# A change to a kernel

A Trainium2 kernel in raw Bass. Each change is traced through the code before it is run; then its result is given, and at the end why.

## The inputs

From the reference program:

~~~python
kernel_name = 'mk_adj_resnorm_d1_adj_r2_d5c88d'
_drawn_inputs = setup_inputs
def setup_inputs(seed: int=0):
    np.random.seed(seed)
    _w = jnp.asarray
    def _rec_inputs():
        import jax
        import jax.numpy as jnp
        _gk = jax.random.key(seed)
        x = -0.0005207 + 1.001 * jax.random.normal(jax.random.fold_in(_gk, 1), (2048, 256), jnp.float32)
        _a = jax.random.bernoulli(jax.random.fold_in(_gk, 2), 0.00390625, (2048, 2048))
        _a = jnp.logical_or(_a, jnp.swapaxes(_a, -1, -2))
        _a = jnp.logical_or(_a, jnp.eye(2048, dtype=bool))
        adj = _a.astype(jnp.int32)
        return (x, adj)
    x, adj = _rec_inputs()
    def _L0_gnn_setup():
        import jax, jax.numpy as jnp
        import numpy as np
        N = 2048
        STATE_DIM = 256
        OUTPUT_DIM = 256
        N_STEPS = 5
        W_STD = 0.02
        def _lin_params(key, out_dim, in_dim):
            W = jax.random.normal(key, (out_dim, in_dim), dtype=jnp.float32) * W_STD
            b = jnp.zeros((out_dim,), dtype=jnp.float32)
            return (W, b)
        key = jax.random.key(seed)
        ks = jax.random.split(key, 10)
        prop_state = jax.random.normal(ks[0], (N, STATE_DIM), dtype=jnp.float32)
        A = jax.random.randint(ks[1], (N, N), 0, 2, dtype=jnp.int64)
        in_W, in_b = _lin_params(ks[2], STATE_DIM, STATE_DIM)
        out_W, out_b = _lin_params(ks[3], STATE_DIM, STATE_DIM)
        r_W, r_b = _lin_params(ks[4], STATE_DIM, 3 * STATE_DIM)
        z_W, z_b = _lin_params(ks[5], STATE_DIM, 3 * STATE_DIM)
        h_W, h_b = _lin_params(ks[6], STATE_DIM, 3 * STATE_DIM)
        o1_W, o1_b = _lin_params(ks[7], STATE_DIM, STATE_DIM)
        o2_W, o2_b = _lin_params(ks[8], OUTPUT_DIM, STATE_DIM)
        return {'prop_state': prop_state, 'A': A, 'in_W': in_W, 'in_b': in_b, 'out_W': out_W, 'out_b': out_b, 'r_W': r_W, 'r_b': r_b, 'z_W': z_W, 'z_b': z_b, 'h_W': h_W, 'h_b': h_b, 'o1_W': o1_W, 'o1_b': o1_b, 'o2_W': o2_W, 'o2_b': o2_b}
    _L0_gnn_all = _L0_gnn_setup()
    _L0_gnn_in = {k: v for k, v in _L0_gnn_all.items() if k in ('in_W', 'in_b', 'out_W', 'out_b', 'r_W', 'r_b', 'z_W', 'z_b', 'h_W', 'h_b', 'o1_W', 'o1_b', 'o2_W', 'o2_b')}
    del _L0_gnn_all
    return {'x': x, 'adj': adj, 'L0_gnn_in_W': _L0_gnn_in['in_W'], 'L0_gnn_in_b': _L0_gnn_in['in_b'], 'L0_gnn_out_W': _L0_gnn_in['out_W'], 'L0_gnn_out_b': _L0_gnn_in['out_b'], 'L0_gnn_r_W': _L0_gnn_in['r_W'], 'L0_gnn_r_b': _L0_gnn_in['r_b'], 'L0_gnn_z_W': _L0_gnn_in['z_W'], 'L0_gnn_z_b': _L0_gnn_in['z_b'], 'L0_gnn_h_W': _L0_gnn_in['h_W'], 'L0_gnn_h_b': _L0_gnn_in['h_b'], 'L0_gnn_o1_W': _L0_gnn_in['o1_W'], 'L0_gnn_o1_b': _L0_gnn_in['o1_b'], 'L0_gnn_o2_W': _L0_gnn_in['o2_W'], 'L0_gnn_o2_b': _L0_gnn_in['o2_b']}
def setup_inputs(seed=0):
    import zlib
    import numpy as np
    out = dict(_drawn_inputs(seed))
    spreads = {'L0_gnn_in_b': (0.0, 0.298),
     'L0_gnn_out_b': (0.0, 0.1),
     'L0_gnn_r_b': (0.0, 2.0),
     'L0_gnn_z_b': (0.0, 2.0),
     'L0_gnn_h_b': (0.0, 0.8),
     'L0_gnn_o1_b': (0.0, 0.1),
     'L0_gnn_o2_b': (0.0, 0.1)}
    factors = {'L0_gnn_r_W': 200.0}
    for name, (base, spread) in spreads.items():
        noise = np.random.default_rng([zlib.crc32(name.encode()), seed]).standard_normal(out[name].shape)
        drawn = base * np.exp(spread * noise) if base else spread * noise
        out[name] = jnp.asarray(drawn.astype(out[name].dtype))
    for name, factor in factors.items():
        out[name] = (out[name] * factor).astype(out[name].dtype)
    return out
~~~

## The kernel

This version passes the check below. Parts that the changes do not touch are left out, as marked.

~~~python
from contextlib import ExitStack
import concourse.bass as bass
from concourse import mybir
F32 = mybir.dt.float32
F32R = mybir.dt.float32r
I32 = mybir.dt.int32
U32 = mybir.dt.uint32
U16 = mybir.dt.uint16
U8 = mybir.dt.uint8
ALU = mybir.AluOpType
ACT = mybir.ActivationFunctionType
P = 128
CW = 512
EPS = 1e-5
N_STEPS = 5
MISMATCHES = 1 << 23
def wait(eng, sem, value):
    if not isinstance(value, int) or value > 0:
        eng.wait_ge(sem, value)
def fast_path(nc, block, flag, flag_ready, y_stored, x, adj, in_W, in_b, out_W, out_b, r_W, r_b, z_W, z_b, h_W, h_b,
              o1_W, o1_b, o2_W, o2_b, out):
    N, D = x.shape
    NB, NC, DB = N // P, N // CW, D // P
    BC = CW // P
    NG = 3
    R, Z, H = range(NG)
    HI, LO = range(2)
    NP = NB // 2
    RING, STAGES = 4, 3
    LEAD = RING
    LAST = N_STEPS - 1
    WARM_UP = 7
    S_GATE = NC * NG * DB
# ... lines 34 to 40 stand in the diff
            return ctx.enter_context(nc.sbuf_tensor(name, shape, dt))
        def sem(name):
            return ctx.enter_context(nc.semaphore(name))
        ident = sb("ident", [P, P])
        ones = sb("ones", [P, P])
        eps = sb("eps", [P, 1])
        ones_r = sb("ones_r", [P, P], F32R)
        rows = sb("rows", [P, 2, NB, D], F32R)
        stateT = sb("stateT", [P, DB, N])
# ... lines 50 to 60 left out
        gates = work[:, 0:6, :].rearrange("p (g e) w -> p g e w", g=NG)
# ... lines 62 to 75 left out
        above = sb("above", [P, NC * NP])
# ... lines 77 to 80 left out
        early = stateT[:, :, :].rearrange("p d n -> p (d n)")
# ... lines 82 to 97 left out
        PACK = 8
        NPK = NB // PACK
        N_PACKS = 2 * NPK * (PACK - 1)
        flat_stage = stage[:, :, :, :].rearrange("p s a w -> p (s a w)")
        pack_rows = flat_stage[:, 0:NPK * N // 4].bitcast(U32).rearrange("p (g w) -> p g w", g=NPK)
        pack_cols = flat_stage[:, NPK * N // 4:2 * NPK * N // 4].bitcast(U32).rearrange("p (b g w) -> p b g w", b=NB, g=NPK)
        rows_u8 = flat_stage[:, 0:NPK * N // 4].bitcast(U8).rearrange("p (g c w) -> p g c w", g=NPK, c=NC)
        cols_u8 = flat_stage[:, NPK * N // 4:2 * NPK * N // 4].bitcast(U8).rearrange("p (b g w) -> p b g w", b=NB, g=NPK)
        pack_f = flat_stage[:, 2 * NPK * N // 4:2 * NPK * N // 4 + 2 * CW].bitcast(F32).rearrange("p (n w) -> p n w", n=2)
        y = a8[:, 0:2, :, :].rearrange("p c b w -> p (c b w)").bitcast(F32).rearrange("p (b d) -> p b d", d=D)
        x_res = [r.rearrange("p (b d) -> p b d", d=D) for r in [res[:, c, :] for c in range(NC - 1)] + [deg_sum[:, :].bitcast(F32)]]
        fin_c = [[rows[:, part, :, :].rearrange("p b d -> p (b d)")[:, c * DB * CW:(c + 1) * DB * CW]
# ... lines 110 to 115 stand in the diff
        def turn_bank(k, h):
            return t_bank if h == 0 else u_bank[2] if k == NC - 1 else u_bank[0]
        out_bank = [bank[2:4], bank[4:6], bank[6:8], bank[2:4]]
        stage_loaded = [sem(f"f_stage_loaded{i}") for i in range(len(staged))]
        x_loaded = sem("f_x_loaded")
        io_b_loaded = sem("f_io_b_loaded")
        b_loaded = sem("f_b_loaded")
        o2_b_loaded = sem("f_o2_b_loaded")
        w_loaded = [sem(f"f_w_loaded{g}") for g in range(NG)]
# ... lines 125 to 147 left out
        pair_used = sem("f_pair_used")
        check_done = sem("f_check_done")
        check_read = sem("f_check_read")
        degree_read = sem("f_degree_read")
        agg_done = sem("f_agg_done")
        u_hi = sem("f_u_hi")
        u_lo = sem("f_u_lo")
        u_used = sem("f_u_used")
        st_hi = sem("f_st_hi")
        st_lo = sem("f_st_lo")
        gate_done = sem("f_gate_done")
        gate_read = sem("f_gate_read")
        gate_act = sem("f_gate_act")
        rs_ready = sem("f_rs_ready")
# ... lines 162 to 167 stand in the diff
        chain = sem("f_chain")
        odd_link = sem("f_odd_link")
        odd_ready = sem("f_odd_ready")
        odd_done = sem("f_odd_done")
        hid_done = sem("f_hid_done")
        hid_act = sem("f_hid_act")
        hid_hi = sem("f_hid_hi")
        hid_lo = sem("f_hid_lo")
        hid_lo_pool = sem("f_hid_lo_pool")
# ... lines 177 to 201 left out
        def prep_bank(n):
            return bank[(n + 8 - N_PREP % 8) % 8]
        out_v = out.rearrange("(b p) d -> p b d", p=P)
        x_v = x.rearrange("(b p) d -> p b d", p=P)
        adj_v = adj.rearrange("(j p) i -> p j i", p=P)
        BATCHES = [(0, NB - 2 * BC), (NB - 2 * BC, NB - BC), (NB - BC, NB)]
        BY_DVE = [NB - 6, NB - 4, NB - 2]
        BY_POOL = [2, 5, 9]
        starts = [c * BC for c in range(NC)] + [NB - BC // 2, NB]
# ... lines 211 to 216 stand in the diff
                    for n, w in enumerate((in_W, out_W)):
                        sp.dma_start(lin_raw[:, n], w.rearrange("(b p) k -> p b k", p=P)).then_inc(lin_loaded, 16)
            sp.dma_start(x_raw, x_v).then_inc(x_loaded, 16)
            for n, w in enumerate((o1_W, o2_W)):
                sp.dma_start(o_raw[:, n], w.rearrange("(b p) k -> p b k", p=P)).then_inc(o_loaded, 16)
# ... lines 222 to 237 stand in the diff
                wait(sp, y_pool, pool_blocks)
                sp.wait_ge(y_act, b - dve_blocks - pool_blocks)
                sp.dma_start(out_v[:, a:b, :], y[:, a:b, :]).then_inc(y_stored, 16)
        @block.gpsimd
        def _(pool):
            nc.gpsimd.memset(ident[:, :], 0.0).then_inc(zeroed, 1)
            nc.gpsimd.memset(ones[:, :], 1.0).then_inc(const_ready, 1)
            nc.gpsimd.memset(eps[:, :], EPS).then_inc(const_ready, 1)
            pool.wait_ge(zeroed, 1)
# ... lines 247 to 252 left out
            for c in range(NC):
                pool.wait_ge(pair_stored, (c + 1) * NP)
                pool.wait_ge(pair_ready, IN_SUMS + 1)
                wait(pool, deg_part_ready, c)
                for level, w in enumerate(TREE):
                    src = words[:, c, :] if level == 0 else deg_sum[:, :]
                    wait(pool, byte_sum, n)
# ... lines 260 to 263 left out
            for b in range(NB // 2):
                pool.wait_ge(pair_ready, S_PAIR + 8 * (b + 1))
# ... lines 266 to 268 left out
            def low(out_, in_, hi_, s):
                nc.gpsimd.tensor_tensor(out_, in_, hi_.bitcast(F32), ALU.subtract).then_inc(s, 1)
            def split_hidden(c):
                pool.wait_ge(hid_hi, (c + 1) * DB)
                low(hid_c[c % 2][LO][:, 1, :], stateT[:, 1, c * CW:(c + 1) * CW], hid_c[c % 2][HI][:, 1, :], hid_lo_pool)
            split_hidden(1)
            c, e = NC - 1, 1
            old = stateT[:, e, c * CW:(c + 1) * CW]
            pool.wait_ge(gate_act, N_STEPS * S_GATE)
            nc.gpsimd.tensor_tensor(tmp[:, e, :], gates[:, H, e, :], old, ALU.subtract).then_inc(pool_chain, 1)
            pool.wait_ge(pool_chain, 1)
            nc.gpsimd.tensor_tensor(tmp[:, e, :], tmp[:, e, :], gates[:, Z, e, :], ALU.mult).then_inc(pool_chain, 1)
# ... lines 281 to 283 left out
            low(fin_c[c][LO][:, e, :], old, fin_c[c][HI][:, e, :], fin_lo_pool)
# ... lines 285 to 290 left out
        @block.tensor
        def _(pe):
            def three(out_, wh, wl, vh, vl, first, last):
                nc.tensor.matmul(out_, wh, vh, start=first, stop=False)
                nc.tensor.matmul(out_, wh, vl, start=False, stop=False)
                return nc.tensor.matmul(out_, wl, vh, start=False, stop=last)
            def check_turn(n):
                pe.wait_ge(pack_f_ready, n + 1)
                wait(pe, check_read, n)
                for b in range(BC):
                    last = nc.tensor.transpose(t_bank[:, b * P:(b + 1) * P], pack_f[:, n % 2, b * P:(b + 1) * P], ident[:, :])
# ... lines 302 to 315 stand in the diff
                        last = nc.tensor.transpose(turn_bank(k, h)[:, (j * DB + d) * P:(j * DB + d + 1) * P],
                                                   stateT[:, d, b * P:(b + 1) * P], ident[:, :])
                last.then_inc(turn_done, 1)
            def aggregate(t, c, first=False):
# ... lines 320 to 327 stand in the diff
                        if p == 4:
                            turn(t - 1, NC - 1, 0)
                        if p == 5:
                            turn(t - 1, NC - 1, 1)
                        pe.wait_ge(row_lo, (t - 1) * S_TWO + p + 1)
                    if c == 0 and first:
                        pe.wait_ge(x_split, p // 2 + 1)
                    for jj in range(2):
                        j = 2 * p + jj
                        for d in range(DB):
                            for part in (HI, LO):
                                last = nc.tensor.matmul(u_bank[2 * (c % 2) + d][:, :], rows[:, part, j, d * P:(d + 1) * P],
                                                        ring[:, p % RING, jj, :], start=(j == 0 and part == HI),
                                                        stop=(j == NB - 1 and part == LO))
                            if j == NB - 1 and d == 0:
                                last.then_inc(agg_done, 1)
                    last.then_inc(pair_used, 1)
            def gate_chunk(t, c, first=False, last_step=False):
                if first:
                    if c == 0:
                        pe.wait_ge(x_read, NC * DB)
                    degrees(c)
                pe.wait_ge(st_lo, t * S_TWO + (c + 1) * TWO)
                for s in range(2 * DB):
# ... lines 352 to 359 stand in the diff
                        count_odd()
                    if s == 0:
                        pe.wait_ge(u_lo, t * S_TWO + (c + 1) * TWO)
                    fold_part(g_bank[s % 3], g, e, False).then_inc(gate_done, 1)
                for e in range(DB):
                    s = 2 * DB + e
                    wait(pe, gate_read, t * S_GATE + c * GATE + s - 2)
                    last = fold_part(g_bank[s % 3], H, e, True)
                last.then_inc(u_used, 1)
                if last_step and c == NC - 1:
                    hidden(1)
                pe.wait_ge(rs_lo, t * S_TWO + (c + 1) * TWO)
                for e in range(DB):
                    own_part(g_bank[(2 * DB + e) % 3], H, e, rs_c, True).then_inc(gate_done, 1)
            def own_part(b, g, e, v, last=False):
                for k in range(DB):
                    m = three(b[:, :], own[:, HI, k, g, e * P:(e + 1) * P], own[:, LO, k, g, e * P:(e + 1) * P],
                              v[:, HI, k, :], v[:, LO, k, :], k == 0 and not last, k == DB - 1 and last)
                return m
            def fold_part(b, g, e, first):
                for k in range(DB):
                    m = three(b[:, :], fold[:, HI, k, g, e * P:(e + 1) * P], fold[:, LO, k, g, e * P:(e + 1) * P],
                              u_c[:, HI, k, :], u_c[:, LO, k, :], k == 0 and first, k == DB - 1 and not first)
# ... lines 383 to 400 left out
            def prepare():
                for n, (kind, g) in enumerate(PREP):
                    b_ = prep_bank(n)
                    wait(pe, prep_read, n - 7)
                    if kind == "fold":
# ... lines 406 to 412 left out
                    else:
                        if kind == 0:
                            pe.wait_ge(w_loaded[g], 16)
                        if (kind, g) == ("o", 0):
                            pe.wait_ge(o_loaded, 32)
                        raw = o_raw[:, g] if kind == "o" else gate_raw[g]
                        first_block = {0: 0, 1: DB, "own": 2 * DB, "o": 0}[kind]
                        for k in range(DB):
                            for b in range(DB):
                                kk = first_block + k
                                last = nc.tensor.transpose(b_[:, (k * DB + b) * P:(k * DB + b + 1) * P],
                                                           raw[:, b, kk * P:(kk + 1) * P], ident[:, :])
# ... lines 425 to 428 left out
            def hidden(c):
# ... lines 430 to 435 left out
                for e in range(DB):
                    wait(pe, hid_act, (c - 1) * DB + e + 1)
                    for k in range(DB):
                        last = three(u_bank[e][:, :], o_w[:, HI, 0, k, e * P:(e + 1) * P], o_w[:, LO, 0, k, e * P:(e + 1) * P],
                                     v[HI][:, k, :], v[LO][:, k, :], k == 0, k == DB - 1)
                    last.then_inc(hid_done, 1)
            def output(c):
                pe.wait_ge(hid_lo, DB + c)
                wait(pe, hid_lo_pool, c)
# ... lines 445 to 449 left out
                for b in range(BC):
                    for k in range(DB):
                        last = three(out_bank[c][b // 2][:, b % 2 * D:(b % 2 + 1) * D],
                                     v[HI][:, k, b * P:(b + 1) * P], v[LO][:, k, b * P:(b + 1) * P],
                                     o_w[:, HI, 1, k, :], o_w[:, LO, 1, k, :], k == 0, k == DB - 1)
# ... lines 455 to 463 left out
            with pe.Fori(1, LAST) as t:
                step(t)
            aggregate(LAST, 0)
            aggregate(LAST, 1)
            for c in range(NC):
                gate_chunk(LAST, c, last_step=True)
                if c + 2 < NC:
                    aggregate(LAST, c + 2)
# ... lines 472 to 479 left out
        @block.scalar
        def _(act):
            def high(out_, in_, s):
                nc.scalar.activation(out_, in_, ACT.Copy).then_inc(s, 1)
            def expand_staged(c, p):
                q = c * NP + p
                wait(act, pair_used, q + 1 - RING)
                slot, loads = slot_of(q)
                act.wait_ge(stage_loaded[slot], 16 * loads)
                high(ring[:, p % RING], staged[slot], pair_ready)
            def split_u(t, c, d):
                if d == 0:
                    act.wait_ge(agg_done, t * NC + c + 1)
                else:
                    act.wait_ge(pair_used, t * S_PAIR + (c + 1) * NP)
                wait(act, u_used, t * NC + c)
                high(u_c[:, HI, d, :], u_bank[2 * (c % 2) + d][:, :], u_hi)
            def split_state(t, c, e):
                if not (isinstance(t, int) and t == 0):
                    act.wait_ge(state_new, (t - 1) * S_TWO + c * TWO + e + 1)
# ... lines 500 to 508 stand in the diff
                nc.scalar.activation(gates[:, g, e, :], gates[:, g, e, :], ACT.Tanh if g == H else ACT.Sigmoid,
                                     bias=bias[:, g, e:e + 1]).then_inc(gate_act, 1)
            def rs_high(t, c, e):
                wait(act, gate_done, t * S_GATE + c * GATE)
                act.wait_ge(rs_ready, t * S_TWO + c * TWO + e + 1)
                high(rs_c[:, HI, e, :], tmp[:, e, :], rs_hi)
            def gate_chunk(t, c, first, last):
# ... lines 516 to 523 stand in the diff
                    if last and (c, s) in FINAL_AT:
                        final_split(FINAL_AT[c, s])
                    if s < DB:
                        continue
                    if first and c + 2 < NC and s < 2 * DB:
                        expand_staged(c + 2, 2 * (s - DB))
                        expand_staged(c + 2, 2 * (s - DB) + 1)
                    if c == NC - 2 and s == 2 * DB - 1:
                        if first:
                            degree_part(NC - 1)
                        for e in range(DB):
                            split_state(t, NC - 1, e)
                        for d in range(DB):
                            split_u(t, NC - 1, d)
                    if last and (c, s) == (NC - 2, GATE - 1):
# ... lines 539 to 544 stand in the diff
                high(deg_part[:, :], deg_sum[:, 0:TREE[-1]].bitcast(U8), deg_part_ready)
            def final_split(c):
                for e in range(DB):
                    if (c, e) == (NC - 1, 1):
                        act.wait_ge(state_new_pool, 1)
                    else:
                        act.wait_ge(state_new, LAST * S_TWO + c * TWO + e + 1)
                    high(fin_c[c][HI][:, e, :], stateT[:, e, c * CW:(c + 1) * CW], fin_hi)
            def hidden(c):
                hid = stateT[:, :, c * CW:(c + 1) * CW]
                for e in range(DB):
                    act.wait_ge(hid_done, c * DB + e + 1)
                    nc.scalar.activation(hid[:, e, :], u_bank[e][:, :], ACT.Tanh, bias=bias[:, NG, e:e + 1]).then_inc(hid_act, 1)
                for e in range(DB):
                    act.wait_ge(hid_act, c * DB + e + 1)
                    wait(act, o_done, (c - 1) * (BC // 2))
                    high(hid_c[c % 2][HI][:, e, :], hid[:, e, :], hid_hi)
# ... lines 562 to 569 left out
            def step(t, first=False, last=False):
                if first:
                    for m in range(DB):
                        turned_x(m)
                    for m in range(2, NC):
                        x_high(m)
                    for p in range(DB, NP):
                        expand_staged(0, p)
                        turned_x(p)
                    act.wait_ge(x_read, NC * DB)
# ... lines 580 to 587 stand in the diff
                    if c + 2 < NC:
                        aggregate(t, c + 2, first)
            def prepare():
                for n, (kind, g) in enumerate(PREP):
                    if kind in ("own", "fold", "o"):
                        dst = o_w[:, HI, g] if kind == "o" else (own if kind == "own" else fold)[:, HI, :, g, :]
                        act.wait_ge(prep_done, n + 1)
                        high(dst, prep_bank(n)[:, :].rearrange("p (k d) -> p k d", d=D), prep_hi)
                    for what, m in ACT_AHEAD.get((kind, g), ()):
# ... lines 597 to 600 left out
            def x_high(m):
                act.wait_ge(x_loaded, 16)
                high(rows[:, HI, m * BC:(m + 1) * BC, :], x_raw[:, m * BC:(m + 1) * BC, :], x_hi)
            def turned_x(m):
                act.wait_ge(x_turned, m + 1)
                nc.scalar.activation(stateT[:, m % DB, m // DB * CW:(m // DB + 1) * CW], bank[m][:, :], ACT.Copy)\
# ... lines 607 to 609 left out
            for n, b in ((R, r_b), (Z, z_b), (H, h_b), (NG, o1_b)):
# ... lines 611 to 617 left out
            with act.Fori(1, LAST) as t:
                step(t)
            step(LAST, last=True)
# ... lines 621 to 633 left out
        @block.vector
        def _(dve):
            def low(out_, in_, hi_, s):
                nc.vector.tensor_tensor(out_, in_, hi_.bitcast(F32), ALU.subtract).then_inc(s, 1)
            def expand(t, c, p):
                wait(dve, pair_used, t * S_PAIR + c * NP + p + 1 - RING)
                nc.vector.tensor_copy(ring[:, p % RING], a8[:, c, 2 * p:2 * p + 2, :]).then_inc(pair_ready, 1)
            def store_pair(c, p):
                q = c * NP + p
# ... lines 643 to 646 left out
                if q in (NP // 2, NP):
                    dve.wait_ge(pair_ready, (IN_CHUNK_0 if q < NP else IN_CHUNK_1) + 1)
                    dve.wait_ge(pair_stored, (IN_CHUNK_0 if q < NP else IN_CHUNK_1) + 1)
                nc.vector.tensor_scalar(a8[:, c, 2 * p:2 * p + 2, :], staged[slot].bitcast(U32), 1.0, 0.0,
                                        ALU.mult, ALU.max, accum_out=above[:, q:q + 1]).then_inc(pair_stored, 1)
            def pack(i):
                kind, g = i // (PACK - 1) % 2, i // (2 * (PACK - 1))
                k = PACK - 2 - i % (PACK - 1)
                m = PACK * g + k
                if kind == 0:
                    acc = pack_rows[:, g, :].rearrange("p (c w) -> p c w", c=NC)
                    first, block = (a8[:, :, b, :].bitcast(U32) for b in (PACK * g + PACK - 1, m))
                else:
                    acc = pack_cols[:, :, g, :]
                    first, block = (a8[:, b // BC, :, b % BC * P:(b % BC + 1) * P].bitcast(U32) for b in (PACK * g + PACK - 1, m))
                wait(dve, packed, i)
                nc.vector.scalar_tensor_tensor(out=acc, in0=first if k == PACK - 2 else acc, scalar=1, in1=block,
                                               op0=ALU.logical_shift_left, op1=ALU.bitwise_or).then_inc(packed, 1)
            def check_expand(n):
                wait(dve, check_done, n - 1)
                nc.vector.tensor_copy(pack_f[:, n % 2, :], rows_u8[:, n // NC, n % NC, :]).then_inc(pack_f_ready, 1)
            def check(n):
                dve.wait_ge(check_done, n + 1)
                wait(dve, check_read, n)
# ... lines 671 to 676 left out
                    store_pair(c, p)
                else:
                    expand(t, c, p)
            def split_u(t, c, d):
                dve.wait_ge(u_hi, t * S_TWO + c * TWO + d + 1)
                low(u_c[:, LO, d, :], u_bank[2 * (c % 2) + d][:, :], u_c[:, HI, d, :], u_lo)
            def split_state(t, c, e):
                dve.wait_ge(st_hi, t * S_TWO + c * TWO + e + 1)
                low(st_c[:, LO, e, :], stateT[:, e, c * CW:(c + 1) * CW], st_c[:, HI, e, :], st_lo)
# ... lines 686 to 696 stand in the diff
            def rs(t, c, e):
                dve.wait_ge(gate_act, t * S_GATE + c * GATE + e + 1)
                nc.vector.tensor_tensor(tmp[:, e, :], gates[:, R, e, :], stateT[:, e, c * CW:(c + 1) * CW],
                                        ALU.mult).then_inc(rs_ready, 1)
            def rs_low(t, c, e):
                dve.wait_ge(rs_hi, t * S_TWO + c * TWO + e + 1)
                low(rs_c[:, LO, e, :], tmp[:, e, :], rs_c[:, HI, e, :], rs_lo)
            def update(t, c):
                old = [stateT[:, e, c * CW:(c + 1) * CW] for e in range(DB)]
                n = 2 * (t * S_TWO + c * TWO)
                for e in range(DB):
                    dve.wait_ge(gate_act, t * S_GATE + c * GATE + H * DB + e + 1)
                    nc.vector.tensor_tensor(tmp[:, e, :], gates[:, H, e, :], old[e], ALU.subtract).then_inc(chain, 1)
                for e in range(DB):
                    dve.wait_ge(chain, n + e + 1)
                    nc.vector.tensor_tensor(tmp[:, e, :], tmp[:, e, :], gates[:, Z, e, :], ALU.mult).then_inc(chain, 1)
# ... lines 713 to 718 stand in the diff
                elif c == NC - 2 and not last:
                    ahead = (t + 1, 0, False)
                else:
                    ahead = None
# ... lines 723 to 731 stand in the diff
                    if last and (c, s) == (NC - 1, 0):
                        split_hidden(0)
                def last_check(s):
                    if last and c < NPK:
                        n = c * NC + s
                        check(n)
                        if n + 2 < NPK * NC:
                            check_expand(n + 2)
                if first:
                    dve.wait_ge(degree_done, c + 1)
                    nc.vector.tensor_copy(degree[:, c * CW:(c + 1) * CW], t_bank[:, :]).then_inc(degree_read, 1)
# ... lines 743 to 770 stand in the diff
                if c == NC - 2:
                    for e in range(DB):
                        split_state(t, NC - 1, e)
                    for d in range(DB):
                        split_u(t, NC - 1, d)
                gate(t, c, 4)
                gate(t, c, 5)
# ... lines 778 to 783 stand in the diff
                        split_u(t, c - 1, n)
                    else:
                        split_state(t, c - 1, n - DB)
                    i = ((t - 1) * (NC - 1) + c - 1) * 2 * DB + n
                    if 0 <= i < N_PACKS:
                        if i == 0:
                            dve.wait_ge(pair_stored, S_PAIR)
                        pack(i)
            def step(t, first=False, last=False):
                if first:
                    for p in range(NP):
                        store_pair(0, p)
                    for p in range(LEAD):
                        store_pair(1, p)
# ... lines 798 to 804 stand in the diff
                    expand(t, 0, 7)
                    for p in range(LEAD):
                        expand(t, 1, p)
                aggregate(t, 1, first)
                if last:
                    dve.wait_ge(packed, N_PACKS)
                    check_expand(0)
                    check_expand(1)
                for c in range(NC):
# ... lines 814 to 818 left out
            def prepare():
                hi = 0
                for n, (kind, g) in enumerate(PREP):
                    if kind in ("own", "fold", "o"):
                        dst = o_w[:, :, g] if kind == "o" else (own if kind == "own" else fold)[:, :, :, g, :]
                        hi += 1
                        dve.wait_ge(prep_hi, hi)
                        low(dst[:, LO], prep_bank(n)[:, :].rearrange("p (k d) -> p k d", d=D), dst[:, HI], prep_read)
                    else:
                        dve.wait_ge(prep_done, n + 1)
                        nc.vector.tensor_copy(gate_T[g % 2][:, kind * DB:(kind + 1) * DB, :].rearrange("p k d -> p (k d)"),
                                              prep_bank(n)[:, :]).then_inc(prep_read, 1)
                    for what, m in DVE_AHEAD.get((kind, g), ()):
                        if what == "x":
                            dve.wait_ge(x_hi, m + 1)
                            low(rows[:, LO, m * BC:(m + 1) * BC, :], x_raw[:, m * BC:(m + 1) * BC, :],
                                rows[:, HI, m * BC:(m + 1) * BC, :], x_split)
                        else:
                            degree_weight(m)
            def degree_weight(g):
# ... lines 839 to 841 left out
                for e in range(DB):
                    wait(dve, deg_w_ready, g * DB + e)
# ... lines 844 to 846 left out
            def final_split(c):
                for e in range(1 if c == NC - 1 else DB):
                    dve.wait_ge(fin_hi, c * DB + e + 1)
                    low(fin_c[c][LO][:, e, :], stateT[:, e, c * CW:(c + 1) * CW], fin_c[c][HI][:, e, :], fin_lo)
            def split_hidden(c):
                for e in range(DB if c == 0 else 1):
                    dve.wait_ge(hid_hi, c * DB + e + 1)
                    low(hid_c[c % 2][LO][:, e, :], stateT[:, e, c * CW:(c + 1) * CW], hid_c[c % 2][HI][:, e, :], hid_lo)
# ... lines 855 to 869 left out
            for t in range(1, LAST):
                step(t)
            step(LAST, last=True)
            def update_first(t, c):
                old = stateT[:, 0, c * CW:(c + 1) * CW]
                n = 2 * (t * S_TWO + c * TWO)
                dve.wait_ge(gate_act, t * S_GATE + c * GATE + H * DB + 1)
                nc.vector.tensor_tensor(tmp[:, 0, :], gates[:, H, 0, :], old, ALU.subtract).then_inc(chain, 1)
                dve.wait_ge(chain, n + 1)
                nc.vector.tensor_tensor(tmp[:, 0, :], tmp[:, 0, :], gates[:, Z, 0, :], ALU.mult).then_inc(chain, 1)
                dve.wait_ge(chain, n + 2)
                nc.vector.tensor_tensor(old, old, tmp[:, 0, :], ALU.add).then_inc(state_new, 1)
# ... lines 882 to 906 left out
            update_first(LAST, NC - 1)
# ... lines 908 to 920 left out
def general_path(nc, block, flag, flag_ready, fast_stored, fast_stores, x, adj, in_W, in_b, out_W, out_b, r_W, r_b, z_W, z_b, h_W, h_b,
                 o1_W, o1_b, o2_W, o2_b, out):
    N, D = x.shape
    NB = N // P
    NC = N // CW
    DB = D // P
    BC = CW // P
    NG = 3
    KB = NG * DB
    R, Z, H = range(NG)
    with ExitStack() as ctx:
# ... lines 932 to 935 left out
        def sem(name):
            return ctx.enter_context(nc.semaphore("g_" + name))
        a_dram = nc.dram_tensor("a_dram", [N, N], F32, kind="Internal").ap()
        at_dram = nc.dram_tensor("at_dram", [N, N], F32, kind="Internal").ap()
        ident = sb("ident", [P, P])
        xb = sb("xb", [P, NB, D])
        stateT = sb("stateT", [P, DB, N])
# ... lines 943 to 952 left out
        gates = sb("gates", [P, NG, DB, CW])
# ... lines 954 to 999 left out
        @block.sync
# ... lines 1001 to 1045 left out
        @block.gpsimd
# ... lines 1047 to 1056 left out
        @block.tensor
        def _(pe):
            pe.wait_ge(flag_ready, 1)
            with pe.If(pe.value_load(flag, min_val=0, max_val=MISMATCHES) != 0):
# ... lines 1061 to 1098 left out
                with pe.Fori(0, N_STEPS) as t:
                    pe.wait_ge(state_ready, 1 + t * NC * DB)
                    for b in range(NB):
                        if b >= 2:
                            pe.wait_ge(proj_read, t * NB + b - 1)
                        for k in range(DB):
                            last = nc.tensor.matmul(bank[b % 2][:, :], stateT[:, k, b * P:(b + 1) * P],
                                                    lin_T[:, 0:2, k, :], start=(k == 0), stop=(k == DB - 1))
                        last.then_inc(proj_done, 1)
                    with pe.Fori(0, NC) as c:
# ... lines 1109 to 1129 left out
                        for s in range(NG * DB):
                            g, e = s // DB, s % DB
                            pe.wait_ge(gate_read, 1 + q * NG * DB + (s - 1 if s >= 2 else 0))
                            for k in range(KB):
                                if k < 4:
                                    rhs = a_io[:, k, :]
                                elif g == H:
# ... lines 1137 to 1139 left out
                                else:
                                    rhs = stateT[:, k - 4, bass.ds(c * CW, CW)]
# ... lines 1142 to 1146 left out
                with pe.Fori(0, NC) as c:
                    pe.wait_ge(hid_ready, 1 + c * DB)
                    for e in range(DB):
                        for k in range(DB):
                            last = nc.tensor.matmul(bank[e][:, :], lin_T[:, 2, k, e * P:(e + 1) * P],
                                                    stateT[:, k, bass.ds(c * CW, CW)], start=(k == 0), stop=(k == DB - 1))
# ... lines 1153 to 1160 left out
        @block.scalar
        def _(act):
            act.wait_ge(flag_ready, 1)
            with act.If(act.value_load(flag, min_val=0, max_val=MISMATCHES) != 0):
                act.wait_ge(fast_done, 1)
                with act.Fori(0, N_STEPS * NC) as q:
                    act.wait_ge(state_ready, 1 + q * DB)
                    for s in range(NG * DB):
                        g, e = s // DB, s % DB
                        act.wait_ge(gate_done, q * NG * DB + s + 1)
                        nc.scalar.activation(gates[:, g, e, :], bank[6 + s % 2][:, :], ACT.Tanh if g == H else ACT.Sigmoid,
# ... lines 1172 to 1179 left out
        @block.vector
        def _(dve):
            dve.wait_ge(flag_ready, 1)
            with dve.If(dve.value_load(flag, min_val=0, max_val=MISMATCHES) != 0):
# ... lines 1184 to 1197 left out
                for d in range(DB):
                    for c in range(NC):
                        dve.wait_ge(prep_done, n + 1)
                        nc.vector.tensor_copy(stateT[:, d, c * CW:(c + 1) * CW], bank[n % 8][:, :]).then_inc(prep_copied, 1)
# ... lines 1202 to 1210 left out
                with dve.Fori(0, N_STEPS) as t:
# ... lines 1212 to 1214 left out
                    with dve.Fori(0, NC) as c:
# ... lines 1216 to 1219 left out
                        for e in range(DB):
                            dve.wait_ge(gate_read, 1 + q * NG * DB + e + 1)
                            nc.vector.tensor_tensor(rs[:, e, :], gates[:, R, e, :], stateT[:, e, bass.ds(c * CW, CW)], ALU.mult).then_inc(rs_ready, 1)
                        for e in range(DB):
                            se = stateT[:, e, bass.ds(c * CW, CW)]
                            u = 2 * (q * DB + e)
                            dve.wait_ge(gate_read, 1 + q * NG * DB + H * DB + e + 1)
                            nc.vector.tensor_tensor(tmp[:, e, :], gates[:, H, e, :], se, ALU.subtract).then_inc(link, 1)
                            dve.wait_ge(link, u + 1)
                            nc.vector.tensor_tensor(tmp[:, e, :], tmp[:, e, :], gates[:, Z, e, :], ALU.mult).then_inc(link, 1)
# ... lines 1230 to 1253 left out
def gnn_kernel(nc, *args):
    with (nc.sbuf_tensor("flag", [1, 1], I32) as flag, nc.semaphore("flag_ready") as flag_ready,
          nc.semaphore("fast_stored") as fast_stored, nc.Block() as block):
        fast_stores = fast_path(nc, block, flag[:, :], flag_ready, fast_stored, *args)
        general_path(nc, block, flag[:, :], flag_ready, fast_stored, fast_stores, *args)
_INS = ["x", "adj"] + ["L0_gnn_" + n for n in ("in_W", "in_b", "out_W", "out_b", "r_W", "r_b", "z_W", "z_b", "h_W", "h_b",
                                              "o1_W", "o1_b", "o2_W", "o2_b")]
def kernel(**inputs):
# ... lines 1262 to 1267 left out
    for name in _INS:
        a = _np.ascontiguousarray(inputs[name])
        arrays[f"in_{name}_dram"] = a
        args.append(nc.dram_tensor(f"in_{name}_dram", a.shape, _mybir.dt.from_np(a.dtype), kind="ExternalInput").ap())
    out = nc.dram_tensor("out_0_dram", inputs["x"].shape, _mybir.dt.float32, kind="ExternalOutput").ap()
# ... lines 1273 to 1275 left out
~~~

## The check

Each version is built for the chip and then run in the instruction-level simulator with its race detector on. The run must end, and the outputs must be finite and agree with the reference within bounds. A version can fail by a data race, a semaphore race, a deadlock, NaN or inf, wrong values, a read of memory that it has not written, or a refusal by the build. The simulator fills memory that was never written with NaN and refuses most reads of bytes that still belong to an earlier tile.

## Change 1, to the kernel above

~~~diff
--- before.py
+++ after.py
@@ -34,7 +34,7 @@
     GATE = NG * DB
     S_TWO, TWO = NC * DB, DB
     S_PAIR = NC * NP
-    T_AT = {(2, 0): (0, 0), (2, 1): (0, 1), (2, 2): (1, 0), (2, 3): (1, 1), (3, 2): (2, 0), (3, 3): (2, 1)}
+    BY_DMA = NC - 1
     FINAL_AT = {(2, 1): 0, (2, 2): 1, (3, 2): 2}
     with ExitStack() as ctx:
         def sb(name, shape, dt=F32):
@@ -110,6 +110,9 @@
                   .rearrange("p (k w) -> p k w", k=DB) for part in (HI, LO)] for c in range(NC)]
         hid_c = [[ring[:, 2 * n + part] for part in (HI, LO)] for n in range(2)]
         bank = [ctx.enter_context(nc.psum_tensor(f"bank{i}", [P, CW], F32)) for i in range(8)]
+        SQ, NQ = 32, P // 32
+        turned_T = gates[:, H, :, :].rearrange("p e w -> p (e w)").rearrange("p (c b e d) -> p c b e d", c=NQ, b=BC, e=DB)
+        turned_dram = nc.dram_tensor("turned_dram", [BY_DMA, NQ, SQ, NQ, BC * DB, SQ], F32, kind="Internal").ap()
         u_bank = bank[0:4]
         g_bank = bank[4:7]
         t_bank = bank[7]
@@ -162,6 +165,9 @@
         rs_hi = sem("f_rs_hi")
         rs_lo = sem("f_rs_lo")
         turn_done = sem("f_turn_done")
+        turned = sem("f_turned")
+        turn_stored = [sem(f"f_turn_stored{k}") for k in range(BY_DMA)]
+        rows_loaded = [sem(f"f_rows_loaded{k}") for k in range(BY_DMA)]
         row_hi = sem("f_row_hi")
         row_lo = sem("f_row_lo")
         state_new = sem("f_state_new")
@@ -211,6 +217,19 @@
         TREE = [NB // 2 * CW // 4 >> n for n in range(4)]
         @block.sync
         def _(sp):
+            def turn_store(t, k):
+                sp.wait_ge(turned, DB * (t * BY_DMA + k + 1))
+                wait(sp, rows_loaded[k], 16 * NQ * NQ * t)
+                sp.dma_start(turned_dram[k].rearrange("r a c m d -> (r a) (c m d)"),
+                             turned_T.rearrange("p c b e d -> p (c b e d)")).then_inc(turn_stored[k], 16)
+            def turn_load(t, k):
+                sp.wait_ge(turn_stored[k], 16 * (t + 1))
+                sp.wait_ge(pair_used, (t + 1) * S_PAIR)
+                for n in range(NQ):
+                    for r in range(NQ):
+                        sp.dma_start(rows[n * SQ:(n + 1) * SQ, LO, k * BC:(k + 1) * BC, :].bitcast(F32)
+                                     .rearrange("a b (e r d) -> a (b e) r d", e=DB, r=NQ)[:, :, r, :],
+                                     turned_dram[k, r, :, n]).then_inc(rows_loaded[k], 16)
             for g, w in enumerate((r_W, z_W, h_W)):
                 sp.dma_start(gate_raw[g], w.rearrange("(b p) k -> p b k", p=P)).then_inc(w_loaded[g], 16)
                 if g == 1:
@@ -222,16 +241,30 @@
             for c in range(NC):
                 for p in range(NP):
                     q = c * NP + p
+                    if (c, p) == (NC - 1, NP // 2):
+                        turn_store(0, 0)
                     slot, loads = slot_of(q)
                     if loads > 1:
                         before = slot if loads == 2 else q - STAGES
                         sp.wait_ge(pair_ready, before + 1)
                         sp.wait_ge(pair_stored, before + 1)
                     sp.dma_start(staged[slot], adj_v[:, 2 * p:2 * p + 2, c * CW:(c + 1) * CW]).then_inc(stage_loaded[slot], 16)
+            turn_store(0, 1)
+            for k in range(2):
+                turn_load(0, k)
+            turn_store(0, 2)
+            turn_load(0, 2)
             for c in range(NC):
                 if c == NC - 1:
                     sp.wait_ge(deg_part_ready, NC)
                 sp.dma_start(x_res[c], x_v[:, c * BC:(c + 1) * BC, :]).then_inc(xr_loaded, 16)
+            for t in range(1, LAST):
+                for k in range(2):
+                    turn_store(t, k)
+                for k in range(2):
+                    turn_load(t, k)
+                turn_store(t, 2)
+                turn_load(t, 2)
             for a, b in zip(starts, starts[1:]):
                 dve_blocks, pool_blocks = (sum(m < b for m in blocks) for blocks in (BY_DVE, BY_POOL))
                 wait(sp, y_dve, dve_blocks)
@@ -302,14 +335,11 @@
                 last.then_inc(check_done, 1)
             def degrees(c):
                 pe.wait_ge(deg_part_ready, c + 1)
-                if c == NC - 1:
-                    pe.wait_ge(row_lo, sum(k[0] < c for k in T_AT))
                 nc.tensor.matmul(t_bank[:, :], ones_r[:, :], deg_part[:, :], start=True, stop=True).then_inc(degree_done, 1)
-            def turn(t, k, h, first=False):
+            def turn(t, k, h):
                 wait(pe, state_new, t * S_TWO + (k + 1) * TWO)
                 wait(pe, row_lo, t * S_TWO + 2 * k + h - 1)
-                if first:
-                    pe.wait_ge(degree_read, NC if k == 2 else NC - 1)
+                pe.wait_ge(degree_read, NC)
                 for j in range(2):
                     for d in range(DB):
                         b = k * BC + 2 * h + j
@@ -320,8 +350,6 @@
                 wait(pe, u_lo, t * S_TWO + (c - 1) * TWO)
                 if first:
                     pe.wait_ge(x_read, min(NC * DB, (c + 1) * TWO))
-                elif c == 0:
-                    pe.wait_ge(row_lo, (t - 1) * S_TWO + 2 * (NC - 1))
                 for p in range(NP):
                     pe.wait_ge(pair_ready, t * S_PAIR + c * NP + p + 1)
                     if c == 0 and not first:
@@ -352,8 +380,6 @@
                     g, e = s // DB, s % DB
                     wait(pe, gate_read, t * S_GATE + c * GATE + s - 2)
                     own_part(g_bank[s % 3], g, e, st_c)
-                    if (c, s) in T_AT and not last_step:
-                        turn(t, *T_AT[c, s], first)
                     if last_step and c < NPK:
                         check_turn(c * NC + s)
                     if last_step and (c, s) == (NPK, 1):
@@ -500,9 +526,14 @@
                 wait(act, gate_done, t * S_GATE + (c - 1) * GATE + 2 * DB)
                 high(st_c[:, HI, e, :], stateT[:, e, c * CW:(c + 1) * CW], st_hi)
             def row_high(t, k, h):
-                act.wait_ge(turn_done, t * S_TWO + 2 * k + h + 1)
                 b = k * BC + 2 * h
-                high(rows[:, HI, b:b + 2, :].rearrange("p b d -> p (b d)"), turn_bank(k, h)[:, :], row_hi)
+                if k < BY_DMA:
+                    act.wait_ge(rows_loaded[k], 16 * NQ * NQ * (t + 1))
+                    raw = rows[:, LO, b:b + 2, :].rearrange("p b d -> p (b d)").bitcast(F32)
+                else:
+                    act.wait_ge(turn_done, t * 2 + h + 1)
+                    raw = turn_bank(k, h)[:, :]
+                high(rows[:, HI, b:b + 2, :].rearrange("p b d -> p (b d)"), raw, row_hi)
             def gate(t, c, s):
                 act.wait_ge(gate_read, t * S_GATE + c * GATE + s + 1)
                 g, e = s // DB, s % DB
@@ -516,8 +547,8 @@
                 if first and c < NC - 1:
                     degree_part(c)
                 for s in range(GATE):
-                    if (c, s) in T_AT and not last:
-                        row_high(t, *T_AT[c, s])
+                    if c == NC - 1 and s in (2, 3) and not last:
+                        row_high(t, 1, s - 2)
                     gate(t, c, s)
                     if s < DB:
                         rs_high(t, c, s)
@@ -539,6 +570,9 @@
                         hidden(0)
                     if last and (c, s) == (NC - 1, 2 * DB - 1):
                         hidden(1)
+                if c == NC - 2 and not last:
+                    for h in range(2):
+                        row_high(t, 0, h)
             def degree_part(c):
                 act.wait_ge(deg_summed, c + 1)
                 wait(act, degree_done, c)
@@ -580,8 +614,9 @@
                     for p in range(LEAD):
                         expand_staged(1, p)
                 else:
-                    for h in range(2):
-                        row_high(t - 1, NC - 1, h)
+                    for k in (NC - 2, NC - 1):
+                        for h in range(2):
+                            row_high(t - 1, k, h)
                 aggregate(t, 1, first)
                 for c in range(NC):
                     gate_chunk(t, c, first, last)
@@ -686,11 +721,14 @@
             def row_low(t, k, h):
                 dve.wait_ge(row_hi, t * S_TWO + 2 * k + h + 1)
                 b = k * BC + 2 * h
-                low(rows[:, LO, b:b + 2, :].rearrange("p b d -> p (b d)"), turn_bank(k, h)[:, :],
+                lo = rows[:, LO, b:b + 2, :].rearrange("p b d -> p (b d)")
+                low(lo, lo.bitcast(F32) if k < BY_DMA else turn_bank(k, h)[:, :],
                     rows[:, HI, b:b + 2, :].rearrange("p b d -> p (b d)"), row_lo)
             def gate(t, c, s):
                 g, e = s // DB, s % DB
                 dve.wait_ge(gate_done, t * S_GATE + c * GATE + s + 1)
+                if g == H and c > 0 and t < LAST:
+                    dve.wait_ge(turn_stored[c - 1], 16 * (t + 1))
                 nc.vector.scalar_tensor_tensor(out=gates[:, g, e, :], in0=degree[:, c * CW:(c + 1) * CW],
                                                scalar=deg_w[:, g, e:e + 1], in1=g_bank[s % 3][:, :],
                                                op0=ALU.mult, op1=ALU.add).then_inc(gate_read, 1)
@@ -713,6 +751,13 @@
                 for e in range(DB):
                     dve.wait_ge(chain, n + DB + e + 1)
                     nc.vector.tensor_tensor(old[e], old[e], tmp[:, e, :], ALU.add).then_inc(state_new, 1)
+            def turn_state(t, k):
+                n = 2 * (t * S_TWO + k * TWO)
+                for e in range(DB):
+                    dve.wait_ge(chain, n + 2 * DB)
+                    dve.wait_ge(state_new, t * S_TWO + k * TWO + e + 1)
+                    nc.vector.transpose(turned_T[:, :, :, e, :].rearrange("p c b d -> p b c d"),
+                                        stateT[:, e, k * CW:(k + 1) * CW].rearrange("p (b c d) -> p b c d", b=BC, c=NQ)).then_inc(turned, 1)
             def gate_chunk(t, c, first, last):
                 if c + 2 < NC:
                     ahead = (t, c + 2, first)
@@ -723,9 +768,9 @@
                 def next_pair(p):
                     if ahead:
                         pair(ahead[0], ahead[1], p, ahead[2])
-                def turned(s):
-                    if (c, s) in T_AT and not last:
-                        row_low(t, *T_AT[c, s])
+                def rows_low(k, h):
+                    if c == NC - 1 and not last:
+                        row_low(t, k, h)
                 def final(s):
                     if last and (c, s) in FINAL_AT:
                         final_split(FINAL_AT[c, s])
@@ -743,28 +788,30 @@
                     dve.wait_ge(degree_read, c + 1)
                 if c == NC - 1:
                     update(t, c - 1)
-                turned(0)
+                    if not last:
+                        turn_state(t, c - 1)
                 last_check(0)
                 gate(t, c, 0)
                 final(0)
                 next_pair(0)
                 rs(t, c, 0)
-                turned(1)
+                rows_low(0, 0)
                 last_check(1)
                 gate(t, c, 1)
                 rs_low(t, c, 0)
                 rs(t, c, 1)
                 final(1)
                 next_pair(1)
+                rows_low(0, 1)
                 if last and c == NPK:
                     odd_flag()
                 last_check(2)
                 gate(t, c, 2)
-                turned(2)
+                rows_low(1, 0)
                 rs_low(t, c, 1)
                 final(2)
                 next_pair(2)
-                turned(3)
+                rows_low(1, 1)
                 last_check(3)
                 gate(t, c, 3)
                 next_pair(3)
@@ -778,6 +825,8 @@
             def aggregate(t, c, first):
                 if c >= 2:
                     update(t, c - 2)
+                    if t < LAST:
+                        turn_state(t, c - 2)
                 for n in range(2 * DB):
                     pair(t, c, LEAD + n, first)
                     if n < DB:
@@ -798,7 +847,9 @@
                 else:
                     update(t - 1, NC - 1)
                     expand(t, 0, 4)
+                    row_low(t - 1, NC - 2, 0)
                     expand(t, 0, 5)
+                    row_low(t - 1, NC - 2, 1)
                     row_low(t - 1, NC - 1, 0)
                     expand(t, 0, 6)
                     row_low(t - 1, NC - 1, 1)
~~~

### Trace

1. Hunks in order.
- `T_AT` goes; `BY_DMA = 3`.
- `turned_T` is a view of `gates[:, H]` (2×512 = 4·4·2·32 = 1024 fp32); `turned_dram` is [3,4,32,4,8,32].
- Seven semaphores are added: `turned`, `turn_stored[3]`, `rows_loaded[3]`.
- SP gains `turn_store`/`turn_load`, at q = 28, after the adj loads, and for t = 1..3.
- PE: `degrees` loses a `row_lo` wait, `turn` always waits `degree_read` 4, and `aggregate` and `gate_chunk` lose a wait and a call.
- Act: `row_high` reads `rows` LO for k<3; calls move to the end of chunk 2, chunk 3 s=2,3 and the next step's start.
- DVE: `row_low` works in place, `gate` waits on `turn_stored`, `turn_state` is new, and `row_low` calls move.

2. Is the data layout right? A 32×32 block transpose gives, at partition q·32+i, `turned_T[c,b,e,j]` = stateT[q·32+j, e, k·512+b·128+c·32+i]. The store puts it at dram[k, r=q, a=i, c, (b e), j]. The load for (n,r) writes partition n·32+a, block k·4+b, feature e·128+r·32+d from dram[k,r,a,n,(b e),d] = stateT[r·32+d, e, k·512+b·128+n·32+a]. That is node n·32+a and feature e·128+r·32+d, as needed. Strides b=256 and e=128 merge to (b e). Both load sides are [32,8,32], partitions lie in dim 0, and the last dim is a contiguous 128 B.

3. Operand legality. The DMA destination is bitcast to F32, so source and destination dtypes match and no cast is asked of SP; the Trainium skill ties casts to GpSimd. The transpose is SBUF to SBUF on VectorE in 32×32 blocks, with three free dims. `low` in place has both SBUF inputs at partition 0. The F32R LO bytes that matmuls read are last written by `low`, as F32R output. How the builder handles a multi-dimensional transpose is not visible.

4. Does `turn_state` overwrite gates H too early? `update(t,k)` reads both H halves in its subtracts; each multiply waits the subtract. `dve.wait_ge(chain, n + 2 * DB)` needs all four links, so both reads are complete before even e=0, which writes into both halves. Act's in-place H activation is before that through `gate_act`. The state read follows `state_new` e+1.

5. Is H overwritten before the store has read it? The next H writer is `gate(t,k+1,4)`, which waits `turn_stored[k]` ≥ 16(t+1). For k=2 that is chunk 3; chunk 0 of t+1 comes after it. At t=LAST neither `turn_state` nor the wait occurs (`t < LAST`, `not last`). This also orders `turned`: the next `turn_state` comes after the previous store has finished, so SP's waits 2, 4, 6, 8... each meet one pair of increments.

6. Can SP deadlock in step 0? Load q=27 waits pair 24 ready and stored, which chunk 1 does in `next_pair(0)` and in Act's s=2 `expand_staged(3,0)`. Those follow `aggregate(0,2)`, hence `turn_state(0,0)`. So at q=28 `turned` ≥ 2 is already reachable. DVE's `gate(0,1,4)` then waits `turn_stored[0]`; loads up to 27 need only pairs up to 24, which precede s=4. Act's expansion of q=27 needs `pair_used` 24, the end of PE's `aggregate(0,2)`, which precedes its chunk 1. No cycle. Pairs 28..31 are consumed in `aggregate(0,3)`, after chunk 1.

7. `turn_store(0,1)` follows load 31, which waits pair 28, in `aggregate(0,3)` after `turn_state(0,1)`. `gate(0,2,4)` then gets its store. `turn_load(0,0)` waits `pair_used` 32, from PE's `aggregate(0,3)`, before gate chunk 2. `turn_store(0,2)` needs `turned` 6, produced at the start of DVE chunk 3, before the `gate(0,3,4)` wait. The middle trip t=2 has the same order with 14, 16, 18 and `pair_used` 96.

8. Chunk 3 on DVE and Act: `rows_low(0,0)` waits `row_hi` 8t+1, given by Act after its chunk 2. `rows_low(1,0)` waits 8t+3, given by Act at s=2 before `gate(2)`; Act's s=1 `rs_high` needs DVE's `rs(1)`, which is earlier. `row_high` waits 256(t+1) on `rows_loaded[k]`: 16 DMAs at 16 each, only the full total. Neither path waits on a later DVE instruction.

9. The step boundary. PE at p=4 runs `turn(t-1,3,0)`, which waits `row_lo` 8(t-1)+5: DVE's `row_low(2,0)`, between `expand(t,0,4)` and `expand(t,0,5)`. `expand(t,0,4)` waits only `pair_used` 32t+1, from p=0, whose rows were finished in chunk 3. At p=5 the turn waits 8(t-1)+6, met by `row_low(2,1)` just after `expand(t,0,5)`. `row_low(3,0)` needs the p=4 turn, and `row_low(3,1)` the p=5 turn. Act's order 2,0; 2,1; 3,0; 3,1 agrees. `turn_done` counts 2 per step, matching `t * 2 + h + 1`.

10. Do removed waits leave races? `elif c == 0` waited `row_lo` +6; each pair still waits `row_lo` p+1, and the `row_low` order equals 2k+h = p. `degrees(3)` lost its wait because no step-0 turn now touches `t_bank`; the preceding degree copy is closed by `degree_read` before DVE's `gate(c-1,0)`, whose `gate_read` PE awaited. The bank turn h=1 uses, `u_bank[2]`, was read before PE's chunk 3 `u_lo` wait, and `aggregate(t,1)` reuses it after `row_lo` 8(t-1)+8.

11. Are `rows` overwritten under PE? `turn_load` waits `pair_used` (t+1)·32, all reads of the step, and Act's HI write follows `rows_loaded`. In place, `row_low` waits `row_hi`, so Act has read the raw values. DRAM reuse waits `rows_loaded[k]` 256t; reads wait `turn_stored[k]`. The next loads into `rows_loaded[k]` come only after PE used rows that needed Act's wait. The 16 loads write disjoint bytes.

12. Names: `def turned(s)` in DVE's `gate_chunk` is renamed, and `turned` in `turn_state` is the semaphore. Printed `T_AT` uses are all gone. Moving the `x_res` loads later puts no new wait on a consumer before the printed output stages.

13. Nothing found fails. The riskiest new access is the transpose into live gate storage; `dve.wait_ge(turn_stored[c - 1], 16 * (t + 1))` and the chain wait close it. What remains open is builder acceptance of the transpose pattern and the F32 view. The forecast is a pass.

Verdict before the run: it passes the check (chance of passing: 82 in 100).

### Result

The version passed the check. It also gave the right result on a Trainium2 chip.

## Why change 1 passed

A near version was refused by the build:

~~~text
AssertionError: matmul: the stationary operand (lhsT) lowers to [[8192, 128], [256, 4], [1, 32]], which must be a [K, M] pattern with exactly one free dimension (got 3 dims including the partition dim); slice or rearrange lhsT so its free dims merge (the compiler back end: "RHS AP can only have one free dimension")
  line 324, in fast_path: @block.tensor
  line 498, in _: step(t)
  line 418, in step: aggregate(t, 0, first)
  line 374, in aggregate: last = nc.tensor.matmul(u_bank[2 * (c % 2) + d][:, :], block,
~~~

From that version to this one (the hunks that bear on the fault; one other is left out):

~~~diff
--- before.py
+++ after.py
@@ -114,6 +114,4 @@
         turned_T = gates[:, H, :, :].rearrange("p e w -> p (e w)").rearrange("p (c b e d) -> p c b e d", c=NQ, b=BC, e=DB)
         turned_dram = nc.dram_tensor("turned_dram", [BY_DMA, NQ, SQ, NQ, BC * DB, SQ], F32, kind="Internal").ap()
-        def row_squares(part, k):
-            return rows[:, part, k * BC:(k + 1) * BC, :].rearrange("p b d -> p (b d)").rearrange("p (r w) -> p r w", r=NQ)
         u_bank = bank[0:4]
         g_bank = bank[4:7]
@@ -229,6 +227,8 @@
                 sp.wait_ge(pair_used, (t + 1) * S_PAIR)
                 for n in range(NQ):
-                    sp.dma_start(row_squares(LO, k)[n * SQ:(n + 1) * SQ].bitcast(F32),
-                                 turned_dram[k].rearrange("r a c m d -> c a r (m d)")[n]).then_inc(rows_loaded[k], 16)
+                    for r in range(NQ):
+                        sp.dma_start(rows[n * SQ:(n + 1) * SQ, LO, k * BC:(k + 1) * BC, :].bitcast(F32)
+                                     .rearrange("a b (e r d) -> a (b e) r d", e=DB, r=NQ)[:, :, r, :],
+                                     turned_dram[k, r, :, n]).then_inc(rows_loaded[k], 16)
             for g, w in enumerate((r_W, z_W, h_W)):
                 sp.dma_start(gate_raw[g], w.rearrange("(b p) k -> p b k", p=P)).then_inc(w_loaded[g], 16)
@@ -351,6 +351,4 @@
                 if first:
                     pe.wait_ge(x_read, min(NC * DB, (c + 1) * TWO))
-                elif c == 0:
-                    pe.wait_ge(row_lo, (t - 1) * S_TWO + 2 * (NC - 1))
                 for p in range(NP):
                     pe.wait_ge(pair_ready, t * S_PAIR + c * NP + p + 1)
@@ -367,10 +365,5 @@
                         for d in range(DB):
                             for part in (HI, LO):
-                                if first or j // BC >= BY_DMA:
-                                    block = rows[:, part, j, d * P:(d + 1) * P]
-                                else:
-                                    m = j % BC * DB + d
-                                    block = row_squares(part, j // BC)[:, :, m * SQ:(m + 1) * SQ]
-                                last = nc.tensor.matmul(u_bank[2 * (c % 2) + d][:, :], block,
+                                last = nc.tensor.matmul(u_bank[2 * (c % 2) + d][:, :], rows[:, part, j, d * P:(d + 1) * P],
                                                         ring[:, p % RING, jj, :], start=(j == 0 and part == HI),
                                                         stop=(j == NB - 1 and part == LO))
@@ -536,10 +529,10 @@
                 b = k * BC + 2 * h
                 if k < BY_DMA:
-                    act.wait_ge(rows_loaded[k], 16 * NQ * (t + 1))
-                    half = slice(h * 2 * DB * SQ, (h + 1) * 2 * DB * SQ)
-                    high(row_squares(HI, k)[:, :, half], row_squares(LO, k)[:, :, half].bitcast(F32), row_hi)
+                    act.wait_ge(rows_loaded[k], 16 * NQ * NQ * (t + 1))
+                    raw = rows[:, LO, b:b + 2, :].rearrange("p b d -> p (b d)").bitcast(F32)
                 else:
                     act.wait_ge(turn_done, t * 2 + h + 1)
-                    high(rows[:, HI, b:b + 2, :].rearrange("p b d -> p (b d)"), turn_bank(k, h)[:, :], row_hi)
+                    raw = turn_bank(k, h)[:, :]
+                high(rows[:, HI, b:b + 2, :].rearrange("p b d -> p (b d)"), raw, row_hi)
             def gate(t, c, s):
                 act.wait_ge(gate_read, t * S_GATE + c * GATE + s + 1)
@@ -729,11 +722,7 @@
                 dve.wait_ge(row_hi, t * S_TWO + 2 * k + h + 1)
                 b = k * BC + 2 * h
-                if k < BY_DMA:
-                    half = slice(h * 2 * DB * SQ, (h + 1) * 2 * DB * SQ)
-                    lo = row_squares(LO, k)[:, :, half]
-                    low(lo, lo.bitcast(F32), row_squares(HI, k)[:, :, half], row_lo)
-                else:
-                    low(rows[:, LO, b:b + 2, :].rearrange("p b d -> p (b d)"), turn_bank(k, h)[:, :],
-                        rows[:, HI, b:b + 2, :].rearrange("p b d -> p (b d)"), row_lo)
+                lo = rows[:, LO, b:b + 2, :].rearrange("p b d -> p (b d)")
+                low(lo, lo.bitcast(F32) if k < BY_DMA else turn_bank(k, h)[:, :],
+                    rows[:, HI, b:b + 2, :].rearrange("p b d -> p (b d)"), row_lo)
             def gate(t, c, s):
                 g, e = s // DB, s % DB
~~~

The easiest break was the layout of `rows`. Four loads per block row-group must turn 32×32 squares back into whole rows, because the matmul takes `rows[:, part, j, d * P:(d + 1) * P]` as its stationary operand: 128 contiguous columns, one free dimension.

After step 0 the near version kept each chunk below `BY_DMA` as `row_squares`, so its `block` there was four runs of 32 elements with a step of 256. The message prints exactly that, `[[8192, 128], [256, 4], [1, 32]]`, and states the deciding rule: lhsT must have exactly one free dimension. The rule comes from the message.

The new version moves the regrouping into the DMA. `turn_load` adds the loop over `r` and writes `[:, :, r, :]`, so feature e·128+r·32+d lands in its plain place. `row_high` and `row_low` then use flat slices, and the matmul line stays unchanged from the passing kernel, whose `rows` were always plain.

The near version also kept `elif c == 0:` with a wait for `row_lo` at (t−1)·8+6 before pair 0. In the version that passed, `row_low(t - 1, NC - 2, 0)` follows `expand(t, 0, 4)`, which waits `pair_used` 32t+1, so with that order the kept wait would deadlock. Where the near version placed these lows is not printed, and the build stopped before any run. In the kernel before the change, those two lows ran in chunk 3, before that wait.

The trace in hindsight. The forecast was right. Step 2 decided it: its index trace shows that the loads restore plain rows, which is what keeps lhsT at one free dimension; steps 9 and 10 closed the removed `row_lo` wait.

Step 10 is false in "no step-0 turn now touches `t_bank`": `turn(0, 3, 0)` writes `t_bank`, called at p = 4 of `aggregate(1, 0)`, after `degree_read` reaches 4. The conclusion stands, since that turn comes after `degrees(3)` on PE and waits for the last degree copy.

The result settles the doubts of steps 3 and 13 about the transpose pattern and the F32 view. Step 6 rested on `slot_of` and step 12 on the consumers of `x_res`, both in left-out lines.

To carry over. When a transpose is rebuilt from 32×32 squares through DRAM, trace the indices to the matmul's stationary slice and check that its free dims merge into one; when a producer moves later, recheck each early wait that counted it.
